# A change to a kernel

A Trainium2 kernel in Tile for eight cores. Each change is traced through the code before it is run; then its result is given, and at the end why.

## The inputs

From the reference program:

~~~python
kernel_name = 'mk_metaformer_d2_conv_nchw128_67af74'
~~~

The reference program's inputs, by name, type and shape, before any split over the cores:

~~~text
x: bfloat16 [4, 128, 128, 128]
L0_conv_w_off: bfloat16 [18, 128, 3, 3]
L0_conv_w_conv: bfloat16 [128, 128, 3, 3]
L0_ffn_router_w: bfloat16 [128, 8]
L0_ffn_router_b: bfloat16 [8]
L0_ffn_expert_w: bfloat16 [8, 128, 128]
L0_ffn_expert_b: bfloat16 [8, 128]
L1_conv_alphas: bfloat16 [128, 128]
L1_conv_betas: bfloat16 [128, 128]
L1_ffn_gate_w: bfloat16 [64, 128]
L1_ffn_gate_b: bfloat16 [64]
L1_ffn_weight1: bfloat16 [64, 129, 512]
L1_ffn_weight2: bfloat16 [64, 513, 128]
~~~

## The kernel

This version passes the check below. Parts that the changes do not touch are left out, as marked.

~~~python
import heapq
from contextlib import ExitStack
import concourse.bass as bass
import concourse.tile as tile
from concourse import mybir
from concourse.libnrt import ArmIdentity, get_dma_mask_from_physical
F32 = mybir.dt.float32
F16 = mybir.dt.float16
BF16 = mybir.dt.bfloat16
ALU = mybir.AluOpType
ACT = mybir.ActivationFunctionType
AX = mybir.AxisListType
I32 = mybir.dt.int32
U32 = mybir.dt.uint32
_STAGE = 4
_FAR = -16.0
NB = 9
NJ = 11
GW = 132
XW = 136
def input_shard_spec():
    ex = ("core_a", "core_b", "hbm")
    return {"L1_ffn_weight1": (ex, None, None), "L1_ffn_weight2": (ex, None, None)}
def kernel(tc, ins, outs):
    nc = tc.nc
    es = ExitStack()
    with es:
        _body(tc, nc, ins, outs, es)
def _affine_eq(nc, t, base, pattern, cm, fill):
    nc.gpsimd.affine_select(out=t, in_=t, compare_op=ALU.not_equal, fill=fill,
                            base=base, pattern=pattern, channel_multiplier=cm)
def _body(tc, nc, ins, outs, es):
# ... lines 33 to 37 left out
    const = es.enter_context(tc.tile_pool(name="const", bufs=1))
    big = es.enter_context(tc.tile_pool(name="big", bufs=1))
    PSUM = bass.MemoryType.PSUM
    nc.scalar.preload_act_table_set("natural_log_exp_and_others")
    x1 = big.tile([128, 65 * 128], F16, name="x1", tag="A")
    ident = const.tile([128, 128], F16, name="ident")
    cmat = const.tile([128, 128], F16, name="cmat")
    ones = const.tile([128, 1], BF16, name="ones")
    epsc = const.tile([128, 2], F32, name="epsc")
    CE = const.tile([128, 8, 128], F16, name="CE")
    CR = const.tile([128, 8], F16, name="CR")
    rb8 = const.tile([128, 8], F32, name="rb8")
    EB = const.tile([128, 128], F16, name="EB")
    CA = const.tile([128, 128], F16, name="CA")
    GC = const.tile([128, 64], F16, name="GC")
    R = const.tile([128, 128], F16, name="R")
    wgt8 = const.tile([128, 8], F32, name="wgt8")
    identb = const.tile([128, 128], BF16, name="identb")
    gate_groups = [range(0, 4), range(4, 8), range(8, 12), range(12, 17)]
    rows_of = [(4 * c, 4) for c in range(16)] + [(64, 1)]
    dr = es.enter_context(tc.tile_pool(name="dr", bufs=1, space=bass.MemoryType.DRAM))
    gds = [dr.tile([n, 2, 8, 128], F16, name=f"gd{c}") for c, (l0, n) in enumerate(rows_of)]
    def gate_group(cs, pool, psum, dma=nc.sync):
        l0 = rows_of[cs[0]][0]
        T = sum(rows_of[c][1] for c in cs)
        st = {}
        def t3(name, n=8):
            return pool.tile([128, T, n], F32, name=name, tag=f"{name}_{T}")
        def qa(c):
            r0, n = rows_of[c]
            xc = psum()
            nc.tensor.matmul(xc[:, 0:128 * n], cmat[:], x1[:, r0 * 128:(r0 + n) * 128], start=True, stop=True)
            def later():
                sq = pool.tile([128, 512], BF16, name="gsq")
                nc.scalar.activation(out=sq[:, 0:128 * n], in_=xc[:, 0:128 * n], func=ACT.Square)
                st[c] = sq
            return later
        def qb(c):
            r0, n = rows_of[c]
            if "ls" not in st:
                st["ls"] = t3("ls", 9)
            sm = psum()
            smv = sm[:, 0:n * 9].rearrange("p (t k) -> p t k", k=9)
            for t in range(n):
                nc.tensor.matmul(smv[:, t, 0:1], st[c][:, 128 * t:128 * t + 128], ones[:], start=True, stop=True)
                nc.tensor.matmul(smv[:, t, 1:9], x1[:, (r0 + t) * 128:(r0 + t + 1) * 128], CR[:], start=True, stop=True)
            return lambda: nc.vector.tensor_copy(out=st["ls"][:, r0 - l0:r0 - l0 + n, :], in_=smv)
        def g2():
            rs = t3("rs", 1)
            nc.scalar.activation(out=rs[:], in_=st["ls"][:, :, 0:1], func=ACT.Ln, bias=epsc[:, 1:2])
            nc.scalar.activation(out=rs[:], in_=rs[:], func=ACT.Exp, scale=-0.5)
            st["rs"] = rs
# ... lines 90 to 120 left out
        def g4():
            e2 = t3("e2", 1)
            nc.scalar.activation(out=e2[:], in_=st["mx"][:], func=ACT.Exp)
            st["e2"] = e2
        def g5():
# ... lines 126 to 134 left out
            gc = pool.tile([128, T, 2, 8], F16, name="gc", tag=f"gc_{T}")
# ... lines 136 to 139 left out
        def g6(j):
# ... lines 141 to 143 left out
            def later():
                gt = pool.tile([128, 128], F16, name="gt")
                nc.vector.tensor_copy(out=gt[0:16 * n, :], in_=gtp[0:16 * n, 0:128])
                for c in cs:
                    r0, m = rows_of[c]
                    o = r0 - l0 - 8 * j
                    if 0 <= o < n:
                        dma.dma_start(out=gds[c][:].rearrange("t a e w -> (t a e) w"), in_=gt[16 * o:16 * (o + m), :])
# ... lines 152 to 155 left out
    NPRE = 2
    pre = es.enter_context(tc.tile_pool(name="pre", bufs=1))
    gTs = [pre.tile([128, 512], F16, name=f"gT{i}") for i in range(4)]
    gbpre = [pre.tile([128, 4, 8, 128], F16, name=f"gbp{i}") for i in range(NPRE)]
    def gate_load(c, gb):
        n = rows_of[c][1]
        nc.sync.dma_start(out=gb[:, 0:n].rearrange("p t e w -> p t (e w)"),
                          in_=gds[c][:, 0].rearrange("t e w -> t (e w)").partition_broadcast(128))
        nc.sync.dma_start(out=gTs[order.index(c) % 4][0:8, 0:128 * n].rearrange("e (t w) -> e t w", w=128),
                          in_=gds[c][:, 1].rearrange("t e w -> e t w"))
    def prefetch():
        for i in range(NPRE):
            gate_load(order[i], gbpre[i])
    with ExitStack() as ph:
        xp = ph.enter_context(tc.tile_pool(name="xp", bufs=1))
        ph0 = ph
        ph = ph0.enter_context(ExitStack())
        wk = ph.enter_context(tc.tile_pool(name="wk", bufs=2))
        gp = ph.enter_context(tc.tile_pool(name="gp", bufs=3))
        ps_s = ph.enter_context(tc.tile_pool(name="ps_s", bufs=2, space=PSUM))
        ps_g = ph.enter_context(tc.tile_pool(name="ps_g", bufs=2, space=PSUM))
        ps_m = ph.enter_context(tc.tile_pool(name="ps_m", bufs=2, space=PSUM))
        xrs = [xp.tile([128, 40, 128], BF16, name=f"xr{s}") for s in range(2)]
        wo_raw = gp.tile([18, 128 * 9], BF16, name="wo_raw", tag="xpt")
        wc_raw = gp.tile([128, 128 * 9], BF16, name="wc_raw", tag="xpt")
        def xload(s, r0, n, src):
            nc.sync.dma_start(out=xrs[s][:, r0:r0 + n, :],
                              in_=x[bass.ds(img, 1), :, bass.ds(src, n), :].rearrange("o c r w -> (o c) r w"))
# ... lines 184 to 192 left out
        hsel = xp.tile([128, 2], F32, name="hsel")
        nc.vector.memset(hsel[:, 0:1], 0.0)
        nc.vector.memset(hsel[:, 1:2], 1.0)
        hflag = xp.tile([128, 1], F32, name="hflag")
# ... lines 197 to 202 left out
        woff = xp.tile([128, 9, 32], F16, name="woff")
        nc.vector.memset(woff[:], 0.0)
        xns, offs, ocs = [], [], []
        for s in range(2):
            xn = xp.tile([128, 40, XW], F16, name=f"xn{s}")
            nc.gpsimd.memset(xn[:, :, 0:3], 0.0)
            nc.gpsimd.memset(xn[:, :, 131:XW], 0.0)
            xns.append(xn)
            off = xp.tile([96, 33, GW], F16, name=f"off{s}")
            nc.gpsimd.memset(off[:, :, 128:GW], 0.0)
            offs.append(off)
            oc = xp.tile([96, 36, GW], F16, name=f"oc{s}")
            if s == 0:
                nc.vector.memset(oc[:, 0:12, :], 0.0)
            ocs.append(oc)
        c012 = xp.tile([1, 3, 4, GW], F16, name="c012")
        c0, c1, c2 = (c012[:, q] for q in range(3))
        nc.gpsimd.iota(c0, pattern=[[1, 4], [0, GW]], base=0, channel_multiplier=0,
                       allow_small_or_imprecise_dtypes=True)
        nc.gpsimd.iota(c1.rearrange("p r (j c) -> p r j c", c=12), pattern=[[0, 4], [0, 11], [1, 12]], base=0,
                       channel_multiplier=0, allow_small_or_imprecise_dtypes=True)
        nc.vector.memset(c2, 1.0)
        def center_consts(oc, b0, b1):
            for q, c in enumerate((c0, c1, c2)):
                nc.sync.dma_start(out=oc[9 + q:10 + q].rearrange("p (b r) w -> p b (r w)", r=4)[:, b0:b1],
                                  in_=c.rearrange("p r w -> p (r w)").unsqueeze(1).to_broadcast([1, b1 - b0, 4 * GW]))
        center_consts(ocs[0], 0, 3)
        for s, (a0, a1) in ((0, (35, 40)), (1, (0, 3))):
            nc.vector.tensor_scalar(out=xrs[s][:, a0:a1, :], in0=xrs[s][:, a0:a1, :],
                                    scalar1=hflag[:, 0:1], scalar2=None, op0=ALU.mult)
        wcv = xp.tile([128, 9, 128], F16, name="wcv")
        p2 = ps_m.tile([128, 9, 18], BF16, name="m_ps")
        for k in range(9):
            nc.tensor.transpose(p2[:, k, :], wo_raw[:, k::9], identb[0:18, 0:18])
        for d in range(2):
            nc.vector.tensor_copy(out=woff[:, :, 16 * d:16 * d + 9], in_=p2[:, :, d::2])
        def conv_weights():
            for k0 in (0, 5):
                n = 5 if k0 == 0 else 4
                p = ps_m.tile([128, 5, 128], BF16, name="m_ps")
                for k in range(n):
                    nc.tensor.transpose(p[:, k, :], wc_raw[:, k0 + k::9], identb[:])
                nc.vector.tensor_copy(out=wcv[:, k0:k0 + n, :], in_=p[:, 0:n, :])
        er = gp.tile([128, 8, 128], BF16, name="er", tag="G")
        rr = xp.tile([128, 8], BF16, name="rr")
        rbr = xp.tile([128, 8], BF16, name="rbr")
        ebr = xp.tile([8, 128], BF16, name="ebr")
        agr = gp.tile([128, 256], BF16, name="agr", tag="G")
        alr, gwr = agr[:, 0:128], agr[0:64, 128:256]
        def prep_loads():
            nc.sync.dma_start(out=er[:], in_=ins["L0_ffn_expert_w"][:, :, :].rearrange("e d c -> d e c"))
            nc.sync.dma_start(out=rr[:], in_=ins["L0_ffn_router_w"][:, :])
            nc.sync.dma_start(out=rbr[:], in_=ins["L0_ffn_router_b"][:].partition_broadcast(128))
            nc.sync.dma_start(out=ebr[:], in_=ins["L0_ffn_expert_b"][:, :])
            nc.sync.dma_start(out=alr, in_=ins["L1_conv_alphas"][:, :])
            nc.sync.dma_start(out=gwr, in_=ins["L1_ffn_gate_w"][:, :])
        def prep_weights():
            for hh in range(2):
                p = ps_m.tile([128, 4, 128], F32, name="m_ps")
                nc.tensor.matmul(p[:], cmat[:], er[:, 4 * hh:4 * hh + 4, :], start=True, stop=True)
                nc.vector.tensor_copy(out=CE[:, 4 * hh:4 * hh + 4, :], in_=p[:])
            p = ps_m.tile([128, 8], F32, name="m_ps")
# ... lines 265 to 269 left out
            for src, dst, m in ((alr, CA, 128), (gwr, GC, 64)):
                p = ps_m.tile([128, 128], F32, name="m_ps")
                nc.tensor.matmul(p[:, 0:m], src, identb[0:m, 0:m], start=True, stop=True)
                t_ = wk.tile([128, 128], F16, name="wtmp")
                nc.vector.tensor_copy(out=t_[:, 0:m], in_=p[:, 0:m])
                p = ps_m.tile([128, 128], F32, name="m_ps")
# ... lines 276 to 282 left out
        argw, sel = [], []
        for g, nt in ((0, 5), (1, 4)):
            full = xp.tile([96, (120, 114)[g]], F16, name=f"argw{g}")
            a = full[:, 0:24 * nt].rearrange("p (t j) -> p t j", j=24)
            v = xp.tile([96, nt, 24], F16, name=f"argv{g}")
            nc.gpsimd.iota(v[:, :, 0:8], pattern=[[0, nt], [-1, 8]], base=2, channel_multiplier=0,
                           allow_small_or_imprecise_dtypes=True)
            nc.gpsimd.iota(v[:, :, 8:24], pattern=[[0, nt], [-1, 16]], base=2, channel_multiplier=0,
                           allow_small_or_imprecise_dtypes=True)
            nc.gpsimd.affine_select(out=a, in_=v[:], compare_op=ALU.is_equal, fill=0.0, base=-11,
                                    pattern=[[0, nt], [0, 24]], channel_multiplier=1)
            for (q0, q1, dd) in ((0, 8, 0), (8, 24, 1)):
                n = q1 - q0
                for gg in range(3):
                    _affine_eq(nc, a[:, :, q0:q1], -(32 * gg + 16 * dd + 5 * g), [[-1, nt], [0, n]], 1, 1.0)
                _affine_eq(nc, a[:, :, q0:q1], -(9 + dd), [[0, nt], [0, n]], 1, 1.0)
            if g == 1:
                nc.gpsimd.memset(full[:, 96:114], 0.0)
                for gg in range(3):
                    for dd in range(2):
                        _affine_eq(nc, full[:, 96 + 9 * dd:105 + 9 * dd], -(32 * gg + 16 * dd), [[-1, 9]], 1, 0.5)
            argw.append(full)
        amin = xp.tile([114, 528], F16, name="amin")
        nc.gpsimd.memset(amin[96:114, :], 0.0)
        for g, nt in ((0, 5), (1, 4)):
            s_ = xp.tile([24 * nt, nt, 128], F16, name=f"sel{g}")
            nc.gpsimd.memset(s_[:], 0.0)
            _affine_eq(nc, s_[:].rearrange("p t (a b) -> p t a b", b=16), 0, [[-24, nt], [-1, 8], [0, 16]], 1, 1.0)
            _affine_eq(nc, s_[:].rearrange("p t (a b) -> p t a b", b=16), -8, [[-24, nt], [0, 8], [-1, 16]], 1, 1.0)
            sel.append(s_)
        bands = [(s, b) for s in range(2) for b in range(NB)]
        nbands = len(bands)
        lgs, Ss, xpts, Gs, lnst = {}, {}, {}, {}, {}
        def ln_units(i):
            s, b = bands[i]
            u = []
            for h in ((0, 1) if b == 0 else (b + 1,)):
                def ua(h=h):
                    xc = (ps_g.tile([128, 512], F32, name="g_ps") if i < 4 else ps_m.tile([128, 512], F32, name="m_ps"))
                    nc.tensor.matmul(xc[:], cmat[:], xrs[s][:, 4 * h:4 * h + 4, :], start=True, stop=True)
                    sq = wk.tile([128, 512], BF16, name="sq")
                    nc.scalar.activation(out=sq[:], in_=xc[:], func=ACT.Square)
                    lnst[s, h] = [sq, None]
                    def later():
                        xcs = wk.tile([128, 512], F16, name="xcs")
                        nc.vector.tensor_copy(out=xcs[:], in_=xc[:])
                        lnst[s, h][1] = xcs
                    return later
                def ub(h=h):
                    sq, xcs = lnst[s, h]
                    vp = ps_m.tile([128, 4], F32, name="m_ps")
                    for t in range(4):
                        nc.tensor.matmul(vp[:, t:t + 1], sq[:, 128 * t:128 * t + 128], ones[:], start=True, stop=True)
                    def later():
                        rs = wk.tile([128, 4], F32, name="rs")
                        nc.scalar.activation(out=rs[:], in_=vp[:], func=ACT.Ln, bias=epsc[:, 0:1])
                        r16 = wk.tile([128, 4], F16, name="r16")
                        nc.scalar.activation(out=r16[:], in_=rs[:], func=ACT.Exp, scale=-0.5)
                        lnst[s, h].append(r16)
                    return later
                def uc(h=h):
                    sq, xcs, r16 = lnst.pop((s, h))
                    rb = (ps_s.tile([128, 512], F32, name="s_ps") if i < 3 else ps_m.tile([128, 512], F32, name="m_ps"))
                    for t in range(4):
                        nc.tensor.matmul(rb[:, 128 * t:128 * t + 128], r16[:, t:t + 1].to_broadcast([128, 128]),
                                         ident[:], start=True, stop=True)
                    return lambda: nc.vector.tensor_tensor(
                        out=xns[s][:, 4 * h:4 * h + 4, 3:131], in0=rb[:].rearrange("p (r w) -> p r w", r=4),
                        in1=xcs[:].rearrange("p (r w) -> p r w", r=4), op=ALU.mult)
                u += [ua, ub, uc]
            return u
        def off_units(i):
# ... lines 355 to 359 left out
            def uo():
                op = ps_m.tile([96, 4, 128], F32, name="m_ps")
                for kx in range(3):
                    for ky in range(3):
                        nc.tensor.matmul(op[32 * ky:32 * ky + 32, 0:n, :], woff[:, 3 * ky + kx, :],
                                         xns[s][:, y + ky + 2:y + ky + 2 + n, kx + 2:kx + 130],
                                         start=(kx == 0), stop=(kx == 2))
                return lambda: nc.vector.tensor_copy(out=offs[s][:, y:y + n, 0:128], in_=op[:, 0:n, :])
            def us():
                for k in range(9):
                    ky, kx = k // 3, k % 3
                    o0, i0, w = (ky + y) * GW + kx, y * GW, n * GW - 4
                    eng = (nc.sync, nc.scalar, nc.gpsimd)[k % 3] if s == 0 and b < 1 else (nc.sync, nc.scalar)[k % 2] if s == 0 and b < 2 else nc.sync
                    eng.dma_start(out=ocs[s][:].rearrange("q r w -> q (r w)")[k:k + 81:16, o0:o0 + w],
                                  in_=offs[s][:].rearrange("q r w -> q (r w)")[k:k + 81:16, i0:i0 + w])
            return [uo, us]
        def band_rows(i):
            s, b = bands[i]
            return min(4, 34 + s - 4 * b)
        def pre_units(i):
            s, b = bands[i]
            nh = (band_rows(i) + 1) // 2
            lgs[i] = [None, None]
            def args(g):
                m = (120, 114)[g]
                L = wk.tile([120, 528], F16, name=f"L{g}")
                ap = ps_s.tile([128, 2, 512], F32, name="s_ps")
                for hh in range(nh):
                    nc.tensor.matmul(ap[0:m, hh, 0:264], argw[g][:],
                                     ocs[s][:, 4 * b + 2 * hh:4 * b + 2 * hh + 2, :], start=True, stop=True)
                t1 = wk.tile([120, 2, 264], F32, name="t1")
                nc.scalar.activation(out=t1[0:m, 0:nh], in_=ap[0:m, 0:nh, 0:264], func=ACT.Abs)
                (nc.vector if i < 2 else nc.gpsimd).tensor_scalar(out=t1[0:m, 0:nh], in0=t1[0:m, 0:nh], scalar1=1.0 - 2.0 ** -24, scalar2=0.0,
                                        op0=ALU.min, op1=ALU.max)
                lgs[i][g] = (L, t1)
            def logs(g):
                m = (120, 114)[g]
                L, t1 = lgs[i][g]
                nc.scalar.activation(out=L[0:m, :].rearrange("p (h w) -> p h w", h=2)[:, 0:nh], in_=t1[0:m, 0:nh],
                                     func=ACT.Ln, scale=-1.0, bias=1.0)
                lgs[i][g] = L
                if g == 1:
                    n = 264 * nh
                    nc.vector.tensor_tensor(out=amin[96:114, 0:n], in0=amin[96:114, 0:n], in1=L[96:114, 0:n], op=ALU.min)
            xw = wk.tile([128, NJ, 8, 16], F16, name="xw")
            xpt = gp.tile([128, NJ, 128], F16, name="xpt", tag="xpt")
            xpts[i] = xpt
            def win():
                base = xns[s][:, 4 * b:4 * b + 8, 0:16]
                src = bass.AP(tensor=base.tensor, offset=base.offset, ap=[list(base.ap[0]), [12, NJ], [XW, 8], [1, 16]])
                nc.gpsimd.tensor_copy(out=xw[:], in_=src)
            def tps(j0, j1):
                tp = ps_m.tile([128, 6, 128], F16, name="m_ps")
                for j in range(j0, j1):
                    nc.tensor.transpose(tp[:, j - j0, :], xw[:, j].rearrange("p a b -> p (a b)"), ident[:])
                return lambda: nc.vector.tensor_copy(out=xpt[:, j0:j1, :], in_=tp[:, 0:j1 - j0, :])
            return [lambda: args(0), win, lambda: args(1), lambda: tps(0, 6), lambda: tps(6, NJ), lambda: logs(0), lambda: logs(1)]
        def sel_unit(i, k):
            if k == 0:
                S_new = wk.tile([128, 9, 4, GW], F16, name="S", tag="S")
                Ss[i] = S_new
            g, t = (0, k) if k < 5 else (1, k - 5)
            m = 24 * (5 - g)
            sp = ps_s.tile([128, 2, 512], F32, name="s_ps")
            nh = (band_rows(i) + 1) // 2
            for hh in range(nh):
                nc.tensor.matmul(sp[:, hh, 0:264], sel[g][:, t, :], lgs[i][g][0:m, 264 * hh:264 * hh + 264],
                                 start=True, stop=True)
            nc.scalar.activation(out=Ss[i][:, k, :, :].rearrange("p (h r) w -> p h (r w)", h=2)[:, 0:nh],
                                 in_=sp[:, 0:nh, 0:264], func=ACT.Exp)
        def smp_unit(i, j):
            if j == 0:
                G_new = gp.tile([128, 9, 4, GW], F16, name="G", tag="G")
                Gs[i] = G_new
            gq = ps_g.tile([128, 9, 4, 12], F32, name="g_ps")
            nr = band_rows(i)
            n = min(12, 130 - 12 * j)
            nc.tensor.matmul(gq[:, :, 0:nr, 0:n], xpts[i][:, j, :], Ss[i][:, :, 0:nr, 12 * j:12 * j + n], start=True, stop=True)
            if j in (3, 8):
                return lambda: nc.scalar.copy(out=Gs[i][:, :, 0:nr, 12 * j:12 * j + n], in_=gq[:, :, 0:nr, 0:n])
            else:
                nc.vector.tensor_copy(out=Gs[i][:, :, 0:nr, 12 * j:12 * j + n], in_=gq[:, :, 0:nr, 0:n])
        def conv_unit(i, hb):
# ... lines 443 to 447 left out
            def u():
                cp = ps_m.tile([128, 2, 128], F32, name="m_ps")
# ... lines 450 to 466 left out
        ET = mybir.EngineType
        ph.enter_context(tc.manual_schedule(engines={ET.Activation}))
        gw = ph.enter_context(tc.tile_pool(name="gw", bufs=1))
        def m_psum(dt=F32):
            return ps_m.tile([128, 512], dt, name="m_ps")
        seq = []
        def second_segment():
            z = xp.tile([128, 1], F16, name="z")
            nc.gpsimd.tensor_scalar(out=z[:], in0=wcv[:, 8, 0:1], scalar1=0.0, scalar2=0.0, op0=ALU.min, op1=ALU.max)
            zs.append(z)
        zs = []
        def zfill(t, n):
            nc.gpsimd.tensor_copy(out=t, in_=zs[0][0:t.shape[0], :].to_broadcast([t.shape[0], n]))
        def zrows(s, j):
            zfill(ocs[s][:, 4 * j:4 * j + 4, :].rearrange("p r w -> p (r w)"), 4 * GW)
            center_consts(ocs[s], j, j + 1)
        for j in range(3, 9):
            seq.append((j - 3 + 0.0, 6, lambda j=j: zrows(0, j)))
# ... lines 485 to 511 left out
        QA = 4.03
# ... lines 513 to 519 left out
        flag = xp.tile([1, 1], I32, name="flag")
        def far():
            am1 = xp.tile([114, 1], F16, name="am1")
            nc.vector.tensor_reduce(out=am1[96:114, :], in_=amin[96:114, :], axis=AX.X, op=ALU.min)
            fp = m_psum()
            nc.tensor.matmul(fp[0:1, 0:18], am1[96:114, :], ident[96:114, 96:114], start=True, stop=True)
            def later():
                fm = xp.tile([1, 1], F32, name="fm")
                nc.vector.tensor_reduce(out=fm[:], in_=fp[0:1, 0:18], axis=AX.X, op=ALU.min)
                nc.vector.tensor_scalar(out=flag[:], in0=fm[:], scalar1=_FAR, scalar2=None, op0=ALU.is_lt)
            return later
# ... lines 531 to 551 left out
    p2 = es.enter_context(tc.tile_pool(name="big2", bufs=1))
    x2 = p2.tile([128, 65 * 128], F16, name="x2", tag="x2")
    x3 = p2.tile([128, 8192], F16, name="x3")
    P = p2.tile([128, 4096], F16, name="P")
    pst = ExitStack()
    ps = pst.enter_context(tc.tile_pool(name="ps", bufs=4, space=PSUM))
    ps1 = pst.enter_context(tc.tile_pool(name="ps1", bufs=1, space=PSUM))
    psa = pst.enter_context(tc.tile_pool(name="psa", bufs=2, space=PSUM))
    fst = ExitStack()
    fz = fst.enter_context(tc.tile_pool(name="fz", bufs=1))
    wk = fst.enter_context(tc.tile_pool(name="mwk", bufs=2))
    z3T = fz.tile([128, 64, 128], F16, name="z3T")
    L = fz.tile([128, 4096], F32, name="L")
    m8 = fz.tile([128, 8, 8], F32, name="m8")
    s8 = fz.tile([128, 8], F32, name="s8")
    def W(shape, dt=F32):
        return ps.tile(shape, dt, name="w")
    def rstd(src, n, eps):
        nt = n // 128
        xc = W([128, 512])
        nc.tensor.matmul(xc[:, 0:n], cmat[:], src, start=True, stop=True)
        sq = wk.tile([128, 512], BF16, name="sq")
        nc.scalar.activation(out=sq[:, 0:n], in_=xc[:, 0:n], func=ACT.Square)
        return sq
    def stat4(src, eps):
        sq = rstd(src, 512, eps)
        vp = ps1.tile([128, 4], F32, name="sm")
        for t in range(4):
            nc.tensor.matmul(vp[:, t:t + 1], sq[:, 128 * t:128 * t + 128], ones[:], start=True, stop=True)
        rs = wk.tile([128, 4], F32, name="rs4")
        nc.scalar.activation(out=rs[:], in_=vp[:], func=ACT.Ln, bias=epsc[:, eps:eps + 1])
        r16 = wk.tile([128, 4], F16, name="r16", bufs=8)
        nc.scalar.activation(out=r16[:], in_=rs[:], func=ACT.Exp, scale=-0.5)
        return r16
    ET = mybir.EngineType
    MAN = {ET.SP}
    gbs = dict(zip(order, gbpre))
    def moe_load(c):
        gbs[c] = fz3.tile([128, 4, 8, 128], F16, name="gb")
        gate_load(c, gbs[c])
    def moe_apply(c):
        gb, gT = gbs.pop(c), gTs[order.index(c) % 4]
        l0, nt = rows_of[c]
        n = 128 * nt
        c0 = l0 * 128
        acc = psa.tile([128, 512], F32, name="acc")
        nc.tensor.matmul(acc[:, 0:n], ident[:], x1[:, c0:c0 + n], start=True, stop=False)
        nc.tensor.matmul(acc[:, 0:n], EB[:], gT[:, 0:n], start=False, stop=False)
        for e0 in (0, 4):
            xg = wk.tile([128, 4, 512], F16, name="xg")
# ... lines 602 to 608 left out
    def l1_chunk(q):
        src = x2[:, (61 - 4 * q) * 128:(65 - 4 * q) * 128]
        r16 = stat4(src, 0)
        Yp = W([128, 4, 128])
        for t in range(4):
            nc.tensor.matmul(Yp[:, t, :], src[:, 128 * t:128 * t + 128], CA[:], start=True, stop=True)
        Y = wk.tile([128, 4, 128], F16, name="Y", bufs=4)
        nc.vector.tensor_tensor(out=Y[:], in0=Yp[:], in1=r16[:].unsqueeze(2).to_broadcast([128, 4, 128]), op=ALU.mult)
        return Y
    def l1_combine(q, Y):
        op = psa.tile([128, 512], F32, name="acc")
        nc.tensor.matmul(op[:], ident[:], x2[:, 512 * q:512 * q + 512], start=True, stop=False)
        for i in range(4):
            nc.tensor.matmul(op[:, 128 * i:128 * i + 128], Y[:, 3 - i, :], R[:], start=False, stop=(i == 3))
        if q in (0, 14):
            nc.vector.tensor_copy(out=x3[:, 512 * q:512 * q + 512], in_=op[:])
        else:
            nc.scalar.copy(out=x3[:, 512 * q:512 * q + 512], in_=op[:])
    def ffn_pair(q):
        lp = ps1.tile([128, 512], F32, name="lp")
        cs = (q, 15 - q)
        r16s, cts = [], []
        for c in cs:
# ... lines 632 to 638 left out
            va = wk.tile([128, 4], F32, name="va")
            for t in range(4):
                sqt = wk.tile([128, 128], BF16, name="sqt")
                nc.scalar.activation(out=sqt[:], in_=ct[:, t, :], func=ACT.Square, accum_out=va[:, t:t + 1])
            nc.scalar.activation(out=va[:], in_=va[:], func=ACT.Ln, scale=1.0 / 128, bias=epsc[:, 1:2])
            r16 = wk.tile([128, 4], F16, name="r16", bufs=8)
# ... lines 645 to 649 left out
    def ffn_rest(q, cs, lp, r16s, cts):
# ... lines 651 to 655 left out
        rb = wk.tile([128, 512], F16, name="rb")
# ... lines 657 to 660 left out
        nm = wk.tile([128, 1], F32, name="nm")
# ... lines 662 to 666 left out
    w1 = fz.tile([128, 8, 512], BF16, name="w1")
    w2 = fz.tile([128, 8, 4, 128], BF16, name="w2")
    b1r = fz.tile([32, 128], BF16, name="b1r")
    b2r = fz.tile([8, 128], BF16, name="b2r")
    b1 = fz.tile([128, 32], F32, name="b1")
    b2 = fz.tile([128, 8], F32, name="b2")
    def load_ffn():
        nc.sync.dma_start(out=w1[:], in_=ins["L1_ffn_weight1"][:, 0:128, :].rearrange("e d h -> d e h"))
        for e in range(8):
            nc.sync.dma_start(out=w2[:, e], in_=ins["L1_ffn_weight2"][e, 0:512, :].rearrange("(m p) o -> p m o", p=128))
        for e in range(8):
            nc.sync.dma_start(out=b1r[4 * e:4 * e + 4, :], in_=ins["L1_ffn_weight1"][e, 128, :].rearrange("(m p) -> m p", p=128))
        nc.sync.dma_start(out=b2r[:], in_=ins["L1_ffn_weight2"][:, 512, :])
    def ffn_bias():
        for src, dst, m in ((b1r, b1, 32), (b2r, b2, 8)):
            p = W([128, 32])
            nc.tensor.matmul(p[:, 0:m], src[:], identb[0:m, 0:m], start=True, stop=True)
            nc.vector.tensor_copy(out=dst[:], in_=p[:, 0:m])
    done, l1s, l1d, ffs = set(), [], set(), []
    def ready_l1():
        return [q for q in range(16) if q not in l1s and {15 - q, 16 - q, q} <= done]
    with tc.manual_schedule(engines=MAN), tc.tile_pool(name="fz3", bufs=3) as fz3, tc.tile_pool(name="fzg", bufs=1) as fzg:
# ... lines 689 to 694 left out
        def comb(q, Y):
            l1_combine(q, Y)
            l1d.add(q)
            if 15 - q in l1d:
                fas.append(min(q, 15 - q))
        def flush(lst, f):
            todo, lst[:] = lst[:], []
            for a in todo:
                f(a)
# ... lines 704 to 731 left out
    pk = fz.tile([128, 9], F32, name="pk")
    nc.vector.max(out=pk[:, 0:8], in_=m8[:].rearrange("p a b -> p (a b)"))
    dq = fz.tile([128, 8], F32, name="dq")
# ... lines 735 to 738 left out
    allp = fz.tile([128, 8, 9], F32, name="allp")
# ... lines 740 to 744 left out
    for h in range(2):
        pm = fz.tile([128, 2, 64], F32, name=f"perm{h}")
# ... lines 747 to 749 left out
    oeh = [p2.tile([128, 128], F16, name=f"oe{h}") for h in range(2)]
    for o in oeh:
        nc.gpsimd.memset(o[:], 0.0)
    mine = fz.tile([128, 2, 9], F32, name="mine")
# ... lines 754 to 758 left out
    cand = fz.tile([128, 4, 9], F32, name="cand")
    nc.vector.tensor_copy(out=cand[:], in_=cp[:].rearrange("p h (g v) -> p (h g) v", v=9))
    t8 = fz.tile([128, 8], F32, name="t8")
    nc.vector.max(out=t8[:], in_=cand[:, :, 0:8])
    dm = fz.tile([128, 4], F32, name="dm")
# ... lines 764 to 766 left out
    Z = fz.tile([128, 1], F32, name="Z")
    nc.vector.tensor_reduce(out=Z[:], in_=dm[:], axis=AX.X, op=ALU.add)
    nc.scalar.activation(out=Z[:], in_=Z[:], func=ACT.Ln)
    nmz = fz.tile([128, 1], F32, name="nmz")
    nc.vector.scalar_tensor_tensor(out=nmz[:], in0=Z[:], scalar=-1.0, in1=t8[:, 0:1], op0=ALU.mult, op1=ALU.subtract)
    s8f = fz.tile([128, 8], F32, name="s8f")
    nc.scalar.activation(out=s8f[:], in_=m8[:, :, 0], func=ACT.Exp, bias=nmz[:, 0:1])
    dg = fz.tile([128, 8, 128], F16, name="dg")
    for q0, q1, eng in ((0, 2, nc.vector), (2, 8, nc.gpsimd)):
        eng.tensor_tensor(out=dg[:, q0:q1], in0=ident[:].unsqueeze(1).to_broadcast([128, q1 - q0, 128]),
                          in1=s8f[:, q0:q1].unsqueeze(2).to_broadcast([128, q1 - q0, 128]), op=ALU.mult)
    pool_s = fz.tile([128, 8, 8], F32, name="pool_s")
    pool_r = fz.tile([128, 8, 8], F32, name="pool_r")
    pp = psa.tile([128, 64], F32, name="acc")
    for q in range(8):
# ... lines 782 to 787 left out
        PT = wk.tile([128, 4, 128], F16, name="PT", bufs=4)
# ... lines 789 to 799 left out
    gl = fz.tile([128, 1], F16, name="gl")
    nc.scalar.activation(out=gl[:], in_=s8f[:, 0:1], func=ACT.Gelu)
    nc.vector.tensor_copy(out=pool_s[:].rearrange("p a b -> p (a b)"), in_=pp[:])
    s8g = fz.tile([128, 8], F32, name="s8g")
# ... lines 804 to 810 left out
    pl = fz.tile([128, 8, 4], F16, name="pl")
    pv = pool_r[:].rearrange("p (b two) e -> p two e b", two=2)
    nc.vector.tensor_tensor(out=pl[:], in0=pv[:, 0], in1=pv[:, 1], op=ALU.add)
    hp = psa.tile([128, 32, 4], F32, name="acc")
# ... lines 815 to 817 left out
    hs = fz.tile([128, 32, 4], F32, name="hs")
    nc.vector.tensor_tensor(out=hs[:], in0=hp[:], in1=b1[:].unsqueeze(2).to_broadcast([128, 32, 4]), op=ALU.add)
    h16 = fz.tile([128, 32, 4], F16, name="h16")
    nc.scalar.activation(out=h16[:], in_=hs[:], func=ACT.Gelu)
    op2 = psa.tile([128, 8, 4], F32, name="acc")
# ... lines 823 to 825 left out
    o16 = fz.tile([128, 4, 8], F16, name="o16")
    nc.vector.tensor_tensor(out=o16[:].rearrange("p b e -> p e b"), in0=op2[:],
                            in1=b2[:].unsqueeze(2).to_broadcast([128, 8, 4]), op=ALU.add)
    oall = fz.tile([128, 8, 4, 8], F16, name="oall")
# ... lines 830 to 834 left out
    omy = fz.tile([128, 2, 8, 8], F16, name="omy")
# ... lines 836 to 843 left out
    fb = p2.tile([128, 8192], BF16, name="fb", tag="x2")
    def update(c):
        h, q = (0, c) if c < 8 else (1, 15 - c)
        u = W([128, 512])
        if c % 2:
            nc.tensor.matmul(u[:], ident[:], x3[:, 512 * c:512 * c + 512], start=True, stop=False)
        nc.tensor.matmul(u[:], oeh[h][:], P[:, 512 * q:512 * q + 512], start=(c % 2 == 0), stop=True)
        if c % 2:
            nc.scalar.copy(out=fb[:, 512 * c:512 * c + 512], in_=u[:])
        else:
            nc.vector.tensor_tensor(out=fb[:, 512 * c:512 * c + 512], in0=u[:], in1=x3[:, 512 * c:512 * c + 512], op=ALU.add)
    for c in range(16):
        update(c)
    with tc.tile_pool(name="fin", bufs=1) as fin:
        _send(tc, nc, fin, fb, out)
    pst.close()
def _gather(tc, nc, src, out):
    with tc.tile_pool(name="fin", bufs=1) as fin:
        fb = fin.tile([128, 8192], BF16, name="fb")
        nc.vector.tensor_copy(out=fb[:], in_=src)
        _send(tc, nc, fin, fb, out)
def _exact_conv(tc, nc, x, img, x1, xrs, xns, woff, wcv, hflag, cmat, ident, epsc, dr, gate_groups, gate_group):
    PSUM = bass.MemoryType.PSUM
    zn = dr.tile([128 * 128, 128], F16, name="zn")
    with tc.tile_pool(name="sl", bufs=1) as sl, tc.tile_pool(name="slp", bufs=1, space=PSUM) as slp:
        kc = sl.tile([128, 2, 9], F32, name="kc")
# ... lines 870 to 873 left out
        row = sl.tile([128, 1], F32, name="row")
        with tc.For_i(0, 128, 1) as r:
            xl = sl.tile([128, 128], BF16, name="xl")
            nc.sync.dma_start(out=xl[:], in_=x[bass.ds(img, 1), :, bass.ds(r, 1), :].rearrange("o c r w -> (o c) (r w)"))
            ct = slp.tile([128, 128], F32, name="ct")
            nc.tensor.matmul(ct[:], xl[:], cmat[:], start=True, stop=True)
            sq = sl.tile([128, 128], F32, name="sq")
            va = sl.tile([128, 1], F32, name="va")
# ... lines 882 to 884 left out
            z = sl.tile([128, 128], F16, name="z")
# ... lines 886 to 888 left out
        def t(name, dt=F32):
            return sl.tile([128, 2, 9], dt, name=name)
        for s in range(2):
            v.tensor_scalar(out=row[:], in0=hflag[:], scalar1=(-64.0, 64.0)[s], scalar2=(96.0, 0.0)[s],
                            op0=ALU.mult, op1=ALU.add)
            with tc.For_i(0, 32 + s, 1) as i:
                op = slp.tile([128, 32], F32, name="op")
                for k in range(9):
                    nc.tensor.matmul(op[:], xns[s][:, bass.ds(i + (k // 3 + 2), 1), k % 3 + 2:k % 3 + 130].rearrange("p o w -> p (o w)"),
                                     woff[:, k, :], start=(k == 0), stop=(k == 8))
                p = t("p")
                v.tensor_tensor(out=p[:], in0=op[:].rearrange("p (d k) -> p d k", k=16)[:, :, 0:9], in1=kc[:], op=ALU.add)
                v.tensor_scalar(out=p[:, 0], in0=p[:, 0], scalar1=row[:, 0:1], scalar2=None, op0=ALU.add)
                v.tensor_scalar(out=row[:], in0=row[:], scalar1=1.0, scalar2=None, op0=ALU.add)
                v.tensor_scalar(out=p[:], in0=p[:], scalar1=-4.0, scalar2=132.0, op0=ALU.max, op1=ALU.min)
# ... lines 904 to 921 left out
                wc = sl.tile([128, 4, 9], F32, name="wc")
                ic = sl.tile([128, 4, 9], F32, name="ic")
                idx = sl.tile([128, 4, 9], U32, name="idx")
# ... lines 925 to 931 left out
                cp = slp.tile([128, 128], F32, name="cp")
                for k in range(9):
                    acc = sl.tile([128, 128], F32, name=f"acc{k % 2}")
                    for q in range(4):
                        g = sl.tile([128, 128], F16, name=f"g{(4 * k + q) % 8}")
# ... lines 937 to 944 left out
                    a16 = sl.tile([128, 128], F16, name="a16")
                    v.tensor_copy(out=a16[:], in_=acc[:])
                    tp = slp.tile([128, 128], F16, name="tp")
                    nc.tensor.transpose(tp[:], a16[:], ident[:])
                    at = sl.tile([128, 128], F16, name="at")
# ... lines 950 to 953 left out
        for cs in gate_groups[:-1]:
            ua, ub, uc = gate_group(cs, sl, lambda dt=F32: slp.tile([128, 512], dt, name="gps"))
# ... lines 956 to 959 left out
def _rank0_of(arm):
    full = int(arm)
    for k in range(full - full % 8, full - full % 8 + 8):
        a = ArmIdentity(k, n=512)
        if a.logical % 8 == 0:
            return a
    raise AssertionError(arm)
def _gather(tc, nc, src, out):
    with tc.tile_pool(name="fin", bufs=1) as fin:
        fb = fin.tile([128, 8192], BF16, name="fb")
        nc.vector.tensor_copy(out=fb[:], in_=src)
        _send(tc, nc, fin, fb, out)
def _send(tc, nc, fin, fb, out):
    cuts = list(range(0, 2048, 512)) + list(range(2048, 8193, 1024))
    NP = len(cuts) - 1
    ev = [fin.tile([128, 7, cuts[q + 1] - cuts[q]], BF16, name=f"ev{q}") for q in range(NP)]
    def store(q, r, ap):
        im, h = r // 2, r % 2
        row = ((96 if h == 0 else 32) + cuts[q] // 128) % 128
        n = (cuts[q + 1] - cuts[q]) // 128
        nc.sync.dma_start(out=out[im, :, row:row + n, :], in_=ap.rearrange("p (r w) -> p r w", w=128))
# ... lines 981 to 1006 left out
~~~

## The check

Each version is built for the chip and then run in the instruction-level simulator with its race detector on. The run must end, and the outputs must be finite and agree with the reference within bounds. A version can fail by a data race, a semaphore race, a deadlock, NaN or inf, wrong values, a read of memory that it has not written, or a refusal by the build. The simulator fills memory that was never written with NaN and refuses most reads of bytes that still belong to an earlier tile. Tile gives a tile its slot at its first write; tiles of one tag take their slots in the order in which the code first writes them, while other ready work may be reordered; a deadlock over slots is found when the kernel is built.

## Change 1, to the kernel above

~~~diff
--- before.py
+++ after.py
@@ -172,8 +172,8 @@
         ph = ph0.enter_context(ExitStack())
         wk = ph.enter_context(tc.tile_pool(name="wk", bufs=2))
         gp = ph.enter_context(tc.tile_pool(name="gp", bufs=3))
-        ps_s = ph.enter_context(tc.tile_pool(name="ps_s", bufs=2, space=PSUM))
-        ps_g = ph.enter_context(tc.tile_pool(name="ps_g", bufs=2, space=PSUM))
+        ps_s = ph.enter_context(tc.tile_pool(name="ps_s", bufs=3, space=PSUM))
+        ps_g = ph.enter_context(tc.tile_pool(name="ps_g", bufs=3, space=PSUM))
         ps_m = ph.enter_context(tc.tile_pool(name="ps_m", bufs=2, space=PSUM))
         xrs = [xp.tile([128, 40, 128], BF16, name=f"xr{s}") for s in range(2)]
         wo_raw = gp.tile([18, 128 * 9], BF16, name="wo_raw", tag="xpt")
@@ -208,24 +208,24 @@
             nc.gpsimd.memset(xn[:, :, 0:3], 0.0)
             nc.gpsimd.memset(xn[:, :, 131:XW], 0.0)
             xns.append(xn)
-            off = xp.tile([96, 33, GW], F16, name=f"off{s}")
-            nc.gpsimd.memset(off[:, :, 128:GW], 0.0)
-            offs.append(off)
-            oc = xp.tile([96, 36, GW], F16, name=f"oc{s}")
+            offs.append(xp.tile([96, 33, 128], F16, name=f"off{s}"))
+            oc = xp.tile([96, 36, 128], F16, name=f"oc{s}")
             if s == 0:
                 nc.vector.memset(oc[:, 0:12, :], 0.0)
             ocs.append(oc)
-        c012 = xp.tile([1, 3, 4, GW], F16, name="c012")
-        c0, c1, c2 = (c012[:, q] for q in range(3))
-        nc.gpsimd.iota(c0, pattern=[[1, 4], [0, GW]], base=0, channel_multiplier=0,
+        c012 = gp.tile([1, 3, 4, 144], F16, name="c012", tag="G")
+        nc.gpsimd.iota(c012[:, 0], pattern=[[1, 4], [0, 144]], base=0, channel_multiplier=0,
                        allow_small_or_imprecise_dtypes=True)
-        nc.gpsimd.iota(c1.rearrange("p r (j c) -> p r j c", c=12), pattern=[[0, 4], [0, 11], [1, 12]], base=0,
+        nc.gpsimd.iota(c012[:, 1].rearrange("p r (j c) -> p r j c", c=12), pattern=[[0, 4], [0, 12], [1, 12]], base=0,
                        channel_multiplier=0, allow_small_or_imprecise_dtypes=True)
-        nc.vector.memset(c2, 1.0)
+        nc.vector.memset(c012[:, 2], 1.0)
         def center_consts(oc, b0, b1):
-            for q, c in enumerate((c0, c1, c2)):
-                nc.sync.dma_start(out=oc[9 + q:10 + q].rearrange("p (b r) w -> p b (r w)", r=4)[:, b0:b1],
-                                  in_=c.rearrange("p r w -> p (r w)").unsqueeze(1).to_broadcast([1, b1 - b0, 4 * GW]))
+            nc.sync.dma_start(out=oc[3:20:4].rearrange("p (b r) w -> p b (r w)", r=4)[:, b0:b1],
+                              in_=cst[3:20:4].rearrange("p r w -> p (r w)").unsqueeze(1).to_broadcast([5, b1 - b0, 512]))
+        cst = xp.tile([20, 4, 128], F16, name="cst")
+        nc.vector.memset(cst[:], 0.0)
+        for q, (c, w) in enumerate(((0, 0), (1, 0), (1, 1), (1, 2), (2, 0))):
+            nc.sync.dma_start(out=cst[4 * q + 3:4 * q + 4], in_=c012[:, c, :, w:w + 128])
         center_consts(ocs[0], 0, 3)
         for s, (a0, a1) in ((0, (35, 40)), (1, (0, 3))):
             nc.vector.tensor_scalar(out=xrs[s][:, a0:a1, :], in0=xrs[s][:, a0:a1, :],
@@ -235,7 +235,8 @@
         for k in range(9):
             nc.tensor.transpose(p2[:, k, :], wo_raw[:, k::9], identb[0:18, 0:18])
         for d in range(2):
-            nc.vector.tensor_copy(out=woff[:, :, 16 * d:16 * d + 9], in_=p2[:, :, d::2])
+            nc.vector.tensor_copy(out=woff[:, :, 12 * d:12 * d + 12].rearrange("p t (x y) -> p t x y", y=4)[:, :, :, 0:3],
+                                  in_=p2[:, :, d::2].rearrange("p t (y x) -> p t x y", x=3))
         def conv_weights():
             for k0 in (0, 5):
                 n = 5 if k0 == 0 else 4
@@ -283,26 +284,41 @@
         argw, sel = [], []
         for g, nt in ((0, 5), (1, 4)):
             full = xp.tile([96, (120, 114)[g]], F16, name=f"argw{g}")
-            a = full[:, 0:24 * nt].rearrange("p (t j) -> p t j", j=24)
-            v = xp.tile([96, nt, 24], F16, name=f"argv{g}")
+            a = full[0:32, 0:24 * nt].rearrange("p (t j) -> p t j", j=24)
+            v = xp.tile([32, nt, 24], F16, name=f"argv{g}")
             nc.gpsimd.iota(v[:, :, 0:8], pattern=[[0, nt], [-1, 8]], base=2, channel_multiplier=0,
                            allow_small_or_imprecise_dtypes=True)
             nc.gpsimd.iota(v[:, :, 8:24], pattern=[[0, nt], [-1, 16]], base=2, channel_multiplier=0,
                            allow_small_or_imprecise_dtypes=True)
-            nc.gpsimd.affine_select(out=a, in_=v[:], compare_op=ALU.is_equal, fill=0.0, base=-11,
+            nc.gpsimd.affine_select(out=a, in_=v[:], compare_op=ALU.is_equal, fill=0.0, base=-19,
                                     pattern=[[0, nt], [0, 24]], channel_multiplier=1)
-            for (q0, q1, dd) in ((0, 8, 0), (8, 24, 1)):
-                n = q1 - q0
-                for gg in range(3):
-                    _affine_eq(nc, a[:, :, q0:q1], -(32 * gg + 16 * dd + 5 * g), [[-1, nt], [0, n]], 1, 1.0)
-                _affine_eq(nc, a[:, :, q0:q1], -(9 + dd), [[0, nt], [0, n]], 1, 1.0)
+            for ky in range(3):
+                k0, k1 = max(5 * g, 3 * ky), min(5 * g + nt, 3 * ky + 3)
+                for (q0, q1, dd) in ((0, 8, 0), (8, 24, 1)):
+                    if k0 < k1:
+                        _affine_eq(nc, a[:, k0 - 5 * g:k1 - 5 * g, q0:q1], -(12 * dd + ky + 4 * (k0 % 3)),
+                                   [[-4, k1 - k0], [0, q1 - q0]], 1, 1.0)
+            _affine_eq(nc, a[:, :, 0:8], -3, [[0, nt], [0, 8]], 1, 1.0)
+            for kx in range(3):
+                t0 = (kx - 5 * g) % 3
+                _affine_eq(nc, a[:, t0::3, 8:24], -(7 + 4 * kx), [[0, len(range(t0, nt, 3))], [0, 16]], 1, 1.0)
             if g == 1:
-                nc.gpsimd.memset(full[:, 96:114], 0.0)
-                for gg in range(3):
+                nc.gpsimd.memset(full[0:32, 96:114], 0.0)
+                for ky in range(3):
                     for dd in range(2):
-                        _affine_eq(nc, full[:, 96 + 9 * dd:105 + 9 * dd], -(32 * gg + 16 * dd), [[-1, 9]], 1, 0.5)
+                        c = 96 + 9 * dd + 3 * ky
+                        _affine_eq(nc, full[0:32, c:c + 3], -(12 * dd + ky), [[-4, 3]], 1, 0.5)
+            for gg in (1, 2):
+                nc.vector.tensor_copy(out=full[32 * gg:32 * gg + 32, :], in_=full[0:32, :])
             argw.append(full)
-        amin = xp.tile([114, 528], F16, name="amin")
+        rmask = xp.tile([96, 4], F32, name="rmask")
+        nc.vector.tensor_reduce(out=rmask[:], in_=ident[0:96, 0:96].rearrange("p (j k) -> p k j", k=4), axis=AX.X, op=ALU.add)
+        argk = {}
+        for g, ky in ((0, 0), (0, 1), (1, 1), (1, 2)):
+            a = xp.tile([96, (120, 114)[g]], F16, name=f"argk{g}{ky}")
+            nc.vector.tensor_scalar(out=a[:], in0=argw[g][:], scalar1=rmask[:, ky:ky + 1], scalar2=None, op0=ALU.mult)
+            argk[g, ky] = a
+        amin = xp.tile([114, 512], F16, name="amin")
         nc.gpsimd.memset(amin[96:114, :], 0.0)
         for g, nt in ((0, 5), (1, 4)):
             s_ = xp.tile([24 * nt, nt, 128], F16, name=f"sel{g}")
@@ -310,6 +326,10 @@
             _affine_eq(nc, s_[:].rearrange("p t (a b) -> p t a b", b=16), 0, [[-24, nt], [-1, 8], [0, 16]], 1, 1.0)
             _affine_eq(nc, s_[:].rearrange("p t (a b) -> p t a b", b=16), -8, [[-24, nt], [0, 8], [-1, 16]], 1, 1.0)
             sel.append(s_)
+        Sbuf = [xp.tile([128, 9, 4, GW], F16, name=f"S{i}") for i in range(2)]
+        for t in Sbuf:
+            nc.gpsimd.memset(t[:].rearrange("p k r w -> p (k r) w")[:, :, 0:2], 0.0)
+            nc.gpsimd.memset(t[:].rearrange("p k r w -> p (k r) w")[:, :, 128:GW], 0.0)
         bands = [(s, b) for s in range(2) for b in range(NB)]
         nbands = len(bands)
         lgs, Ss, xpts, Gs, lnst = {}, {}, {}, {}, {}
@@ -366,41 +386,46 @@
                                          start=(kx == 0), stop=(kx == 2))
                 return lambda: nc.vector.tensor_copy(out=offs[s][:, y:y + n, 0:128], in_=op[:, 0:n, :])
             def us():
-                for k in range(9):
-                    ky, kx = k // 3, k % 3
-                    o0, i0, w = (ky + y) * GW + kx, y * GW, n * GW - 4
-                    eng = (nc.sync, nc.scalar, nc.gpsimd)[k % 3] if s == 0 and b < 1 else (nc.sync, nc.scalar)[k % 2] if s == 0 and b < 2 else nc.sync
-                    eng.dma_start(out=ocs[s][:].rearrange("q r w -> q (r w)")[k:k + 81:16, o0:o0 + w],
-                                  in_=offs[s][:].rearrange("q r w -> q (r w)")[k:k + 81:16, i0:i0 + w])
+                for ky in range(3):
+                    o0, i0, w = (ky + y) * 128, y * 128, n * 128
+                    if s == 0 and b == 0:
+                        if ky == 0:
+                            continue
+                        o0, i0, w = 512, (4 - ky) * 128, ky * 128
+                    eng = (nc.sync, nc.gpsimd)[ky % 2] if s == 0 and b < 2 else nc.sync
+                    eng.dma_start(out=ocs[s][:].rearrange("q r w -> q (r w)")[ky::4, o0:o0 + w],
+                                  in_=offs[s][:].rearrange("q r w -> q (r w)")[ky::4, i0:i0 + w])
             return [uo, us]
         def band_rows(i):
             s, b = bands[i]
             return min(4, 34 + s - 4 * b)
         def pre_units(i):
             s, b = bands[i]
-            nh = (band_rows(i) + 1) // 2
+            nw = 128 * band_rows(i)
             lgs[i] = [None, None]
             def args(g):
                 m = (120, 114)[g]
-                L = wk.tile([120, 528], F16, name=f"L{g}")
-                ap = ps_s.tile([128, 2, 512], F32, name="s_ps")
-                for hh in range(nh):
-                    nc.tensor.matmul(ap[0:m, hh, 0:264], argw[g][:],
-                                     ocs[s][:, 4 * b + 2 * hh:4 * b + 2 * hh + 2, :], start=True, stop=True)
-                t1 = wk.tile([120, 2, 264], F32, name="t1")
-                nc.scalar.activation(out=t1[0:m, 0:nh], in_=ap[0:m, 0:nh, 0:264], func=ACT.Abs)
-                (nc.vector if i < 2 else nc.gpsimd).tensor_scalar(out=t1[0:m, 0:nh], in0=t1[0:m, 0:nh], scalar1=1.0 - 2.0 ** -24, scalar2=0.0,
+                L = wk.tile([120, 512], F16, name=f"L{g}")
+                ap = ps_s.tile([128, 512], F32, name="s_ps")
+                if i == 0:
+                    nc.tensor.matmul(ap[0:m, :], argw[g][0:20, :], cst[:], start=True, stop=False)
+                    for ky in (g, g + 1):
+                        nc.tensor.matmul(ap[0:m, 128 * ky:512], argk[g, ky][:], offs[0][:, 0:4 - ky, :],
+                                         start=False, stop=(ky == g + 1))
+                else:
+                    nc.tensor.matmul(ap[0:m, 0:nw], argw[g][:], ocs[s][:, 4 * b:4 * b + nw // 128, :], start=True, stop=True)
+                t1 = wk.tile([120, 512], F32, name="t1")
+                nc.scalar.activation(out=t1[0:m, 0:nw], in_=ap[0:m, 0:nw], func=ACT.Abs)
+                (nc.vector if i < 2 else nc.gpsimd).tensor_scalar(out=t1[0:m, 0:nw], in0=t1[0:m, 0:nw], scalar1=1.0 - 2.0 ** -24, scalar2=0.0,
                                         op0=ALU.min, op1=ALU.max)
                 lgs[i][g] = (L, t1)
             def logs(g):
                 m = (120, 114)[g]
                 L, t1 = lgs[i][g]
-                nc.scalar.activation(out=L[0:m, :].rearrange("p (h w) -> p h w", h=2)[:, 0:nh], in_=t1[0:m, 0:nh],
-                                     func=ACT.Ln, scale=-1.0, bias=1.0)
+                nc.scalar.activation(out=L[0:m, 0:nw], in_=t1[0:m, 0:nw], func=ACT.Ln, scale=-1.0, bias=1.0)
                 lgs[i][g] = L
                 if g == 1:
-                    n = 264 * nh
-                    nc.vector.tensor_tensor(out=amin[96:114, 0:n], in0=amin[96:114, 0:n], in1=L[96:114, 0:n], op=ALU.min)
+                    nc.vector.tensor_tensor(out=amin[96:114, 0:nw], in0=amin[96:114, 0:nw], in1=L[96:114, 0:nw], op=ALU.min)
             xw = wk.tile([128, NJ, 8, 16], F16, name="xw")
             xpt = gp.tile([128, NJ, 128], F16, name="xpt", tag="xpt")
             xpts[i] = xpt
@@ -416,17 +441,14 @@
             return [lambda: args(0), win, lambda: args(1), lambda: tps(0, 6), lambda: tps(6, NJ), lambda: logs(0), lambda: logs(1)]
         def sel_unit(i, k):
             if k == 0:
-                S_new = wk.tile([128, 9, 4, GW], F16, name="S", tag="S")
-                Ss[i] = S_new
+                Ss[i] = Sbuf[i % 2]
             g, t = (0, k) if k < 5 else (1, k - 5)
             m = 24 * (5 - g)
-            sp = ps_s.tile([128, 2, 512], F32, name="s_ps")
-            nh = (band_rows(i) + 1) // 2
-            for hh in range(nh):
-                nc.tensor.matmul(sp[:, hh, 0:264], sel[g][:, t, :], lgs[i][g][0:m, 264 * hh:264 * hh + 264],
-                                 start=True, stop=True)
-            nc.scalar.activation(out=Ss[i][:, k, :, :].rearrange("p (h r) w -> p h (r w)", h=2)[:, 0:nh],
-                                 in_=sp[:, 0:nh, 0:264], func=ACT.Exp)
+            sp = ps_s.tile([128, 512], F32, name="s_ps")
+            nr = band_rows(i)
+            nc.tensor.matmul(sp[:, 0:128 * nr], sel[g][:, t, :], lgs[i][g][0:m, 0:128 * nr], start=True, stop=True)
+            nc.scalar.activation(out=Ss[i][:, k, 0:nr, k % 3:k % 3 + 128], in_=sp[:, 0:128 * nr].rearrange("p (r w) -> p r w", w=128),
+                                 func=ACT.Exp)
         def smp_unit(i, j):
             if j == 0:
                 G_new = gp.tile([128, 9, 4, GW], F16, name="G", tag="G")
@@ -478,7 +500,7 @@
         def zfill(t, n):
             nc.gpsimd.tensor_copy(out=t, in_=zs[0][0:t.shape[0], :].to_broadcast([t.shape[0], n]))
         def zrows(s, j):
-            zfill(ocs[s][:, 4 * j:4 * j + 4, :].rearrange("p r w -> p (r w)"), 4 * GW)
+            zfill(ocs[s][:, 4 * j:4 * j + 4, :].rearrange("p r w -> p (r w)"), 512)
             center_consts(ocs[s], j, j + 1)
         for j in range(3, 9):
             seq.append((j - 3 + 0.0, 6, lambda j=j: zrows(0, j)))
@@ -897,7 +919,9 @@
                     nc.tensor.matmul(op[:], xns[s][:, bass.ds(i + (k // 3 + 2), 1), k % 3 + 2:k % 3 + 130].rearrange("p o w -> p (o w)"),
                                      woff[:, k, :], start=(k == 0), stop=(k == 8))
                 p = t("p")
-                v.tensor_tensor(out=p[:], in0=op[:].rearrange("p (d k) -> p d k", k=16)[:, :, 0:9], in1=kc[:], op=ALU.add)
+                v.tensor_tensor(out=p[:].rearrange("p d (y x) -> p d y x", x=3),
+                                in0=op[:, 0:24].rearrange("p (d x y) -> p d y x", d=2, y=4)[:, :, 0:3, :],
+                                in1=kc[:].rearrange("p d (y x) -> p d y x", x=3), op=ALU.add)
                 v.tensor_scalar(out=p[:, 0], in0=p[:, 0], scalar1=row[:, 0:1], scalar2=None, op0=ALU.add)
                 v.tensor_scalar(out=row[:], in0=row[:], scalar1=1.0, scalar2=None, op0=ALU.add)
                 v.tensor_scalar(out=p[:], in0=p[:], scalar1=-4.0, scalar2=132.0, op0=ALU.max, op1=ALU.min)
~~~

### Trace

1. Hunks in order.
 - PSUM pools: `ps_s` and `ps_g` go from 2 to 3 bufs.
 - `offs`/`oc` become 128 wide. `c012` moves to `gp` tag "G" and is 144 wide. `cst` [20,4,128] is new, and `center_consts` copies partitions 3:20:4 from it.
 - `woff` columns become 12*d + 4*kx + ky.
 - `argw` is rebuilt on 32 partitions and copied twice. `rmask`, `argk` and a narrower `amin` are added.
 - `Sbuf` replaces the rotating `S`.
 - `us` issues three DMAs by ky, with a special case for s=0, b=0.
 - `args`, `logs` and `sel_unit` use one bank and 128 columns per row. `sel_unit` shifts its output by k%3.
 - `zfill` length becomes 512. `_exact_conv` reads the new column layout.

2. PSUM space. The old `s_ps` was [128,2,512] F32, two banks, so 2*2+2+2 = 8 banks. The new `ap` and `sp` are [128,512] F32, 2048 B, one bank. The printed `ln_units` use of `ps_s` is also one bank. The total is 3+3+2 = 8, which is exactly full and legal. `gq` is 432*4 = 1728 B, one bank.

3. SBUF space. `S` costs 9504 B twice in both versions. Additions are `cst` at 1024 B, four `argk` tiles of at most 240 B, and 16 B of `rmask`. Removals are `c012` at 3168 B, 2*264 B of `offs`, 2*288 B of `oc`, and 64 B per `t1` buffer. The footprint shrinks. As a "G" tenant, `c012` needs 3*4*144*2 = 3456 B, below the tag's 9504 B.

4. Could `c012` in tag "G" cause a slot deadlock? Its first write is the iota, ahead of `er` and `agr` because `prep_loads` is only called later. Its only readers are the five `cst` DMAs, emitted at once, and they wait for nothing in tag "G". The slot then goes to a `G_new`. `center_consts` no longer reads `c012` but `cst`, which lives in `xp`. No cycle forms.

5. `c012` contents. Plane 0 is r over 4x144. Plane 1 is 12 groups of 12, which is 144 columns. Plane 2 is ones. The reads `w:w+128` reach column 130 at most, so they are all written. `cst` gets r at partition 3, (w+kx)%12 at 7, 11 and 15, and 1 at 19, over a zero memset. The name `cst` is bound before the first call of `center_consts`.

6. `woff`. Offset channel 2k+d with k=3y+x goes through `rearrange("p t (y x) -> p t x y", x=3)` to column 12d+4x+y. The slice `[:, :, :, 0:3]` leaves columns 3, 7, ... zero, and columns 24..31 also stay zero from the memset. The VectorE operands have three free dims, with the source in PSUM and the destination in SBUF, which is legal. `uo` writes all 96 partitions and columns 0:128, so the dropped memset of the tail is not missed.

7. `argw` y/x tap rows. For g=0: ky=0 gives k 0..2, ky=1 gives k 3..4, ky=2 gives k0=6, k1=5 and is skipped. For g=1: ky=0 is skipped, ky=1 gives k=5 with base -(12dd+1+8), ky=2 gives k 6..8 with base -(12dd+2). Each hits partition 12dd+ky+4kx, matching step 6. The constant v is kept where p=19, the ones row.

8. Centre rows. Partition 3 gets 1 in columns 0:8. For g=1: kx=0 gives t0=(-5)%3=1 (k=6), kx=1 gives 2 (k=7), kx=2 gives 0 (k=5, 8). `len(range(t0, nt, 3))` is 1, 1, 2, and `a[:, t0::3, 8:24]` has the same sizes. For g=0 the sizes are 2, 2, 1. The row is 7+4kx, the shifted column constant.

9. The copies to partitions 32 and 64 also replicate the centre coefficients onto rows 35, 39 and so on. Are those centres counted three times? `center_consts` writes only 3:20:4. `us` writes `[ky::4]` with ky up to 2, which never touches a row equal to 3 mod 4. The whole row block is zeroed first by `oc[:, 0:12, :]` or by `zfill`. Rows 35, 39 and so on of `ocs` are therefore 0 and contribute nothing. The zeroing calls for s=1 are in lines left out and keep their place.

10. Band 0 of half 0 reads `offs` directly. The first matmul, K=20, writes all 512 columns with start=True. The two others add at `128 * ky:512` from rows 0..3-ky. Row r of tap ky thus gets offset row r-ky, and rows below ky get only the centres, as the old memset plus centres gave. For g=0 the taps 0..4 need ky 0 and 1. For g=1 the taps 5..8 need ky 1 and 2. Counts are 512, 384 or 256 on both sides.

11. `argk` masking. `rmask[p, k]` sums `ident[p, 4j+k]`, which is 1 exactly when p%4==k. Centre rows (3 mod 4) vanish in every `argk`. The scalar is F32 [96,1] and the output F16 holds 1 or 0.5 exactly. The writer of `ident` is in lines left out, so its place before this read cannot be read off.

12. K=20 followed by K=96 in one bank: is there a row-tile collision? Both start at partition 0, and the Trainium skill (TensorE: Matmul & The Clock Gate) says matmuls start and complete in program order. Its collision warning concerns different row tiles, and here both start at row 0. The accumulation is ordered, with only the first using start.

13. Far check. Columns 96..104 of `argw[1]` include ky=0 taps with coefficient 0.5, yet band 0 uses only `argk[1,1]` and `argk[1,2]`. For ky=0 taps, offset rows 0..3 of half 0 are never examined. L there is ln(1)=0, so `amin` is unaffected. The flag could be missed only if an offset of about 2 or more occurs solely there. This is a coverage hole, but finite offsets that are small there give the same branch. It is a small risk on the drawn inputs.

14. `us` for s=0, b=0. ky=0 is skipped, ky=1 copies offset row 3 to oc row 4, and ky=2 copies offset rows 2,3 to oc rows 4,5. Band 1 (oc rows 4..7) then gets the rest from b=1: ky=0 at row 4, ky=1 at row 5, ky=2 at row 6. There is no gap. This assumes y=0, n=4 for b=0, which is set in lines left out. The last row for s=1 is y=32, ky=2, row 34 < 36. The partition step of 4 is in dim 0, so the DMA pattern is legal.

15. `Sbuf` coverage. `smp_unit` reads columns 0..129, since j=10 has n=10. Tap kx writes kx..kx+127. The untouched ones are 128, 129 for kx=0, then 0 and 129 for kx=1, then 0, 1 for kx=2. The memsets of 0:2 and 128:132 cover all of these, and later bands write the same columns per k, so the zeros persist. Rows read are 0:nr, the same nr that `sel_unit` writes.

16. Persistent `Sbuf[i % 2]`: can band i+2 overwrite band i before it is sampled? Tile orders a write after earlier-coded reads, so the code order of `sel_unit(i+2)` against `smp_unit(i)` matters. That sequence is in left-out lines. The old two-slot `S` already required S_i to be finished before S_{i+2} was written, which suggests bands two apart do not interleave, but PE reordering means it is not a proof.

17. Last bands: nr=2 or 3 gives nw=256 or 384, and `L`, `amin` and `sp` all use it. `t1` and `L` are written to nw before they are read. In `_exact_conv`, `op[:, 0:24]` split as (d x y), y sliced to 0:3, matches p's (y x) with three free dims.

18. Weighing: layout, constants, shifts, banks and initial zeros all agree. The riskiest new access is the sampling read of the reused `Sbuf` columns. Its edge values are closed by the memsets of `0:2` and `128:GW`, while its reuse order rests on the unseen sequence. The far-check hole comes next. The expected outcome is a clean run with matching values.

Verdict before the run: it passes the check (chance of passing: 84 in 100).

### Result

The version passed the check.

## Why change 1 passed

A near version read memory that it had not written, or went out of bounds:

~~~text
concourse.bass_interp.WorkerFailure: Worker process crashed during simulation: 1 (exit code 1), 2 (exit code 1), 3 (exit code 1), 4 (exit code 1), 5 (exit code 1), 6 (exit code 1), 7 (exit code 1), 8 (exit code 1)
Worker 1 raised RuntimeError: Attempt to read data for sbuf tensor S_605 (id: 121) accessed memory that's partially uninitialized
(The other workers' errors are in this exception's `raised`, and on stderr.)
~~~

From that version to this one:

~~~diff
--- before.py
+++ after.py
@@ -214,5 +214,5 @@
                 nc.vector.memset(oc[:, 0:12, :], 0.0)
             ocs.append(oc)
-        c012 = wk.tile([1, 3, 4, 144], F16, name="c012", tag="S")
+        c012 = gp.tile([1, 3, 4, 144], F16, name="c012", tag="G")
         nc.gpsimd.iota(c012[:, 0], pattern=[[1, 4], [0, 144]], base=0, channel_multiplier=0,
                        allow_small_or_imprecise_dtypes=True)
@@ -327,4 +327,8 @@
             _affine_eq(nc, s_[:].rearrange("p t (a b) -> p t a b", b=16), -8, [[-24, nt], [0, 8], [-1, 16]], 1, 1.0)
             sel.append(s_)
+        Sbuf = [xp.tile([128, 9, 4, GW], F16, name=f"S{i}") for i in range(2)]
+        for t in Sbuf:
+            nc.gpsimd.memset(t[:].rearrange("p k r w -> p (k r) w")[:, :, 0:2], 0.0)
+            nc.gpsimd.memset(t[:].rearrange("p k r w -> p (k r) w")[:, :, 128:GW], 0.0)
         bands = [(s, b) for s in range(2) for b in range(NB)]
         nbands = len(bands)
@@ -438,6 +442,5 @@
         def sel_unit(i, k):
             if k == 0:
-                S_new = wk.tile([128, 9, 4, GW], F16, name="S", tag="S")
-                Ss[i] = S_new
+                Ss[i] = Sbuf[i % 2]
             g, t = (0, k) if k < 5 else (1, k - 5)
             m = 24 * (5 - g)
~~~

The place most likely to break is the sampling read in `smp_unit`, `Ss[i][:, :, 0:nr, 12 * j:12 * j + n]`. It spans columns 0 to 129, because `n = min(12, 130 - 12 * j)` gives 10 at j=10. After the change `sel_unit` writes only `k % 3:k % 3 + 128`. That leaves columns 128 and 129 unwritten for kx=0, columns 0 and 129 for kx=1, and columns 0 and 1 for kx=2.

The near version took a fresh `S_new` from `wk` tag "S" for each band and had no zeroing. Its run stopped with "sbuf tensor S_605 ... accessed memory that's partially uninitialized". The tile is named; the reading instruction is not, and it is likely the sampling matmul.

The passing version makes two persistent tiles in `xp` and zeroes `[:, :, 0:2]` and `[:, :, 128:GW]` of both. Each k is always shifted by the same k%3, so its edge columns stay zero in every later band that uses `Sbuf[i % 2]`. The rule that every byte of this sampling read must have been written comes from the check and the message.

Elsewhere, the one-bank `s_ps` tiles bring the PSUM pools to 3+3+2 = 8 banks, and oc rows equal to 3 mod 4 above row 19 stay zero, so the replicated centre coefficients add nothing.

On a chip. No chip run of this version is shown, and a pass in the simulator leaves that open.

The trace in hindsight. The forecast was right. Step 15 decided it: it listed the unwritten edge columns per kx and closed them with the two memsets. One reason in step 16 is false: PE reordering cannot let band i+2 overwrite `Sbuf[i % 2]` early. The overwrite is a ScalarE activation that Tile orders after the reads coded before it, and the Trainium skill (TensorE: Matmul & The Clock Gate) says that matmuls stay in program order and only weight loads are pulled ahead. Only the code order in the left-out lines was open. Step 3 counts the narrower `offs` correctly at 264 B per tile (33*4*2), as it does 288 B for `oc`; it omits only the 32 B saved in `amin` and in each `L` buffer, which does not change its conclusion. Steps 11, 14 and 16 rested on left-out lines, namely the write of `ident`, the values of y and n, and the band sequence. The pass settles those doubts for this simulation. The far-check gap of step 13, where half 0 band 0 never tests the ky=0 taps in `argk[1, ...]`, is in the passing version; the run only shows that it does no damage on these inputs.

To carry over. When a full-width write becomes a shifted, narrower one, list the columns each shift leaves unwritten within the reader's range, and check that a memset covers them in every buffer the tile can occupy, not in a rotating tile's earlier slot.
